# A change to a kernel

A Trainium2 kernel in Tile for eight cores. Each change is traced through the code before it is run; then its result is given, and at the end why.

## The inputs

From the reference program:

~~~python
kernel_name = 'mk_recurrent_d1_jaxref_r4_e9a0b2'
~~~

The reference program's inputs, by name, type and shape, before any split over the cores:

~~~text
L0_attn_x: bfloat16 [4, 1024, 256]
L0_attn_W_in: bfloat16 [8, 1024, 256]
L0_attn_conv_w: bfloat16 [8, 512, 4]
L0_attn_conv_b: bfloat16 [8, 512]
L0_attn_W_x: bfloat16 [8, 48, 512]
L0_attn_W_dt: bfloat16 [8, 512, 16]
L0_attn_b_dt: bfloat16 [8, 512]
L0_attn_A_log: bfloat16 [8, 512, 16]
L0_attn_D_par: bfloat16 [8, 512]
L0_attn_W_out: bfloat16 [8, 256, 512]
L0_ffn_Wr: bfloat16 [256, 8]
L0_ffn_W1: bfloat16 [8, 256, 1024]
L0_ffn_b1: bfloat16 [8, 1024]
L0_ffn_W2: bfloat16 [8, 1024, 256]
L0_ffn_b2: bfloat16 [8, 256]
~~~

## The kernel

This version passes the check below.

~~~python
from collections import deque
from contextlib import ExitStack
from concourse import mybir, bass
from concourse.libnrt import get_dma_mask_from_physical, logical_to_physical_core_id, PhysicalAddress
from concourse.masks import make_identity
BF = mybir.dt.bfloat16
F = mybir.dt.float32
ACT = mybir.ActivationFunctionType
OP = mybir.AluOpType
POOL = mybir.EngineType.Pool
DEPTH, T, TC, NCH = 8, 1024, 512, 2
NS = 16
FMAX = 3.4028234663852886e38
LIM = 1048576.0
XLIM = 1e24
MANUAL = {mybir.EngineType.Activation, mybir.EngineType.PE}
def input_shard_spec():
    row = ("core_a", "core_b")
    return {
        "L0_attn_x": (row, None, None),
        "L0_attn_conv_w": (None, "hbm", None),
        "L0_attn_conv_b": (None, "hbm"),
        "L0_attn_W_dt": (None, "hbm", None),
        "L0_attn_b_dt": (None, "hbm"),
        "L0_attn_A_log": (None, "hbm", None),
        "L0_attn_D_par": (None, "hbm"),
    }
def kernel(tc, ins, outs):
    nc = tc.nc
    V, S, G, PE, SY = nc.vector, nc.scalar, nc.gpsimd, nc.tensor, nc.sync
    I = {k[3:]: v for k, v in ins.items()}
    I = {k.replace("attn_", "").replace("ffn_", ""): v for k, v in I.items()}
    out = outs[0]
    hs = SY.partition_id() % 2
    hv = V.partition_id() % 2
    with ExitStack() as st:
        cst = st.enter_context(tc.sbuf_pool(name="cst", bufs=1))
        dram = st.enter_context(tc.tile_pool(name="dr", bufs=1, space=bass.MemoryType.DRAM))
        ps = st.enter_context(tc.psum_pool(name="ps", bufs=2))
        psb = st.enter_context(tc.psum_pool(name="psb", bufs=4))
        psy = st.enter_context(tc.psum_pool(name="psy", bufs=1))
        def cl_tile(shape, dt, name):
            return ps.tile(shape, dt, name=name, tag="cl")
        idb = cst.tile([128, 128], BF, name="idb")
        make_identity(nc, idb[:])
        idf = cst.tile([128, 128], F, name="idf")
        make_identity(nc, idf[:])
        onec = cst.tile([128, 1], BF, name="onec")
        V.memset(onec[:], 1.0)
        ones = cst.tile([1, 128], BF, name="ones")
        V.memset(ones[:], 1.0)
        pown = cst.tile([1, NCH, TC], F, name="pown")
        ppar = cst.tile([1, NCH, TC], F, name="ppar")
        x32 = cst.tile([128, 2, T], F, name="x32")
        xb = cst.tile([128, 2, 3 + T], BF, name="xb")
        xto = cst.tile([128, 4, 256], BF, name="xto")
        gate = cst.tile([128, 4, 256], BF, name="gate")
        acc = cst.tile([128, 4, 256], F, name="acc")
        xob = cst.tile([128, 2, 4, 128], BF, name="xob")
        oh = cst.tile([128, 4, 8], F, name="oh")
        b1c = cst.tile([128, 8, 8], F, name="b1c")
        ur = cst.tile([128, NCH, 2, TC], BF, name="ur")
        yr = cst.tile([128, NCH, 2, TC], BF, name="yr")
        dB_d = [dram.tile([128 * 8193], BF, name=f"dB_d{i}") for i in range(2)]
        C_d = [dram.tile([16, TC], BF, name=f"C_d{i}") for i in range(2)]
        every = dram.tile([128, NCH, 8, 512], BF, name="every")
        def full(d, r):
            return d[0:128 * r].rearrange("(k r) -> k r", r=r)
        def diag(d, r):
            return d[:].rearrange("(k r) -> k r", r=r + 1)[:, 0:r].rearrange("k (n m) -> k n m", m=128)[:, :, 0]
        rt = st.enter_context(tc.sbuf_pool(name="rt", bufs=1))
        wt = st.enter_context(tc.sbuf_pool(name="wt", bufs=2))
        w1p = st.enter_context(tc.sbuf_pool(name="w1p", bufs=1))
        cc = st.enter_context(tc.collective(replica_groups=[list(range(8))], shared_outs=[ur[:], yr[:], every[:], ppar[:]], sems=8))
        def exchange(dst, src, sem):
            for arm in tc.SwitchCoreId([POOL], n=128):
                pd = logical_to_physical_core_id(arm.logical ^ 1, 0, trn_type="TRN2")
                mask = get_dma_mask_from_physical(arm.pa.phys, pd)
                pa = PhysicalAddress.from_phys(pd)
                cc.remote_dma(dst, src, remote_sem=sem, pid=pa.pnc, routing_id=pa.rid, dma_engine_mask=mask)
            cc.wait_inc(sem, bin(mask).count("1"), acquire=[dst])
        def prep_load(l):
            wi = w1p.tile([128, 4, 256], BF, name="wi")
            for j in range(2):
                SY.dma_start(wi[:, j, :], I["W_in"][l, bass.ds(hs * 256 + j * 128, 128), :])
                SY.dma_start(wi[:, 2 + j, :], I["W_in"][l, bass.ds(hs * 256 + 512 + j * 128, 128), :])
            cw = w1p.tile([128, 2, 4], BF, name="cw")
            SY.dma_start(cw[:], I["conv_w"][l].rearrange("(b p) r -> p b r", p=128))
            al = w1p.tile([128, 2, 16], BF, name="al")
            SY.dma_start(al[:], I["A_log"][l].rearrange("(b p) r -> p b r", p=128))
            vec = w1p.tile([128, 3, 2], BF, name="vec")
            for j, nm in enumerate(("conv_b", "b_dt", "D_par")):
                SY.dma_start(vec[:, j, :], I[nm][l].rearrange("(b p) -> p b", p=128))
            wd = w1p.tile([128, 2, 16], BF, name="wd")
            SY.dma_start(wd[:], I["W_dt"][l].rearrange("(b p) r -> p b r", p=128))
            wo = w1p.tile([128, 2, 2, 256], BF, name="wo")
            wx = w1p.tile([48, 2, 256], BF, name="wx")
            for s in range(2):
                off = hs * 256 if s == 0 else hs * (-256) + 256
                SY.dma_start(wx[:, s, :], I["W_x"][l, :, bass.ds(off, 256)])
                for db in range(2):
                    SY.dma_start(wo[:, db, s, :], I["W_out"][l, db * 128:(db + 1) * 128, bass.ds(off, 256)])
            return wi, cw, al, vec, wd, wo, wx
        def prep(l, W, loads):
            wi, cw, al, vec, wd, wo, wx = loads
            bias = wt.tile([128, 2, 2], F, name="bias")
            V.tensor_copy(bias[:], vec[:, 0:2, :])
            W["bias"] = bias
            dcw = w1p.tile([128, 8, 128], BF, name="dcw")
            for b in range(2):
                G.tensor_tensor(dcw[:, 4 * b:4 * b + 4], idb[:].unsqueeze(1).to_broadcast([128, 4, 128]), cw[:, b, :].unsqueeze(2).to_broadcast([128, 4, 128]), OP.mult)
            A = wt.tile([128, 2, NS], F, name="A")
            S.activation(A[:], al[:], ACT.Exp)
            V.tensor_scalar(A[:], A[:], -1.0, None, OP.mult)
            W["A"] = A
            dD = wt.tile([128, 2, 128], BF, name="dD")
            G.tensor_tensor(dD[:], idb[:].unsqueeze(1).to_broadcast([128, 2, 128]), vec[:, 2, :].unsqueeze(2).to_broadcast([128, 2, 128]), OP.mult)
            W["dD"] = dD
            yield 1
            wxt = wt.tile([128, 4, 49], BF, name="wxt")
            V.memset(wxt[:, :, 48:49], 1.0)
            p = cl_tile([128, 4, 48], BF, "p_wx")
            for q in range(4):
                PE.transpose(p[:, q, :], wx[:, q // 2, (q % 2) * 128:(q % 2 + 1) * 128], idb[0:48, 0:48])
            S.activation(wxt[:, :, 0:48], p[:], ACT.Copy)
            W["wxt"] = wxt
            yield 1
            wdt = wt.tile([16, 2, 128], BF, name="wdt")
            p = cl_tile([16, 2, 128], BF, "p_wd")
            for cb in range(2):
                PE.transpose(p[:, cb, :], wd[:, cb, :], idb[:])
            S.activation(wdt[:], p[:], ACT.Copy)
            W["wdt"] = wdt
            yield 1
            wz = wt.tile([128, 2, 2, 128], BF, name="wz")
            p = cl_tile([128, 2, 2, 128], BF, "p_wz")
            for db in range(2):
                for cb in range(2):
                    PE.transpose(p[:, db, cb, :], wi[:, 2 + cb, db * 128:(db + 1) * 128], idb[:])
            S.activation(wz[:], p[:], ACT.Copy)
            W["wz"] = wz
            yield 1
            wk = wt.tile([128, 2, 2, 4, 128], BF, name="wk")
            for db in range(2):
                for cb in range(2):
                    p = cl_tile([128, 4, 128], F, "p_wk")
                    for k in range(4):
                        PE.matmul(p[:, k, :], wi[:, cb, db * 128:(db + 1) * 128], dcw[:, cb * 4 + k, :], start=True, stop=True)
                    S.activation(wk[:, db, cb], p[:], ACT.Copy)
                    yield 1
            W["wk"] = wk
            wot = wt.tile([128, 4, 2, 128], BF, name="wot")
            p = cl_tile([128, 4, 2, 128], BF, "p_wo")
            for q in range(4):
                for db in range(2):
                    PE.transpose(p[:, q, db, :], wo[:, db, q // 2, (q % 2) * 128:(q % 2 + 1) * 128], idb[:])
                if q == 1:
                    yield 1
            S.activation(wot[:], p[:], ACT.Copy)
            W["wot"] = wot
            yield 1
        def router():
            xo32 = rt.tile([128, 2, 4, 128], F, name="xo32")
            for db in range(2):
                V.tensor_copy(xo32[:, db].rearrange("p (c b) k -> p c (b k)", b=2), x32[:, db, :].rearrange("p (c h k) -> p c h k", h=2, k=256)[:, :, bass.ds(hv, 1), :].squeeze(2))
            G.tensor_copy(xob[:], xo32[:])
            wr32 = rt.tile([128, 2, 8], F, name="wr32")
            V.tensor_copy(wr32[:], wr[:])
            pl = cl_tile([128, 4, 8], F, "pl")
            for c in range(4):
                for db in range(2):
                    PE.matmul(pl[:, c, :], xo32[:, db, c, :], wr32[:, db, :], start=(db == 0), stop=(db == 1))
            lg = rt.tile([128, 4, 8], F, name="lg")
            V.tensor_copy(lg[:], pl[:])
            mx = rt.tile([128, 4], F, name="mx")
            V.reduce_max(mx[:], lg[:], axis=mybir.AxisListType.X)
            mxb = mx[:].unsqueeze(2).to_broadcast([128, 4, 8])
            yield 1
            sh = rt.tile([128, 4, 8], F, name="sh")
            V.tensor_tensor(sh[:], lg[:], mxb, OP.subtract)
            S.activation(sh[:], sh[:], ACT.Exp)
            sm = rt.tile([128, 4], F, name="sm")
            V.reduce_sum(sm[:], sh[:], axis=mybir.AxisListType.X)
            pm = rt.tile([128, 4], F, name="pm")
            V.reciprocal(pm[:], sm[:])
            rank = rt.tile([128, 4, 8], F, name="rank")
            for e in range(8):
                V.memset(rank[:, :, e], float(8 - e))
            V.tensor_tensor(oh[:], lg[:], mxb, OP.is_ge)
            V.tensor_tensor(oh[:], oh[:], rank[:], OP.mult)
            V.reduce_max(mx[:], oh[:], axis=mybir.AxisListType.X)
            V.tensor_tensor(oh[:], oh[:], mxb, OP.is_equal)
            V.tensor_tensor(oh[:], oh[:], pm[:].unsqueeze(2).to_broadcast([128, 4, 8]), OP.mult)
            yield 1
            pb = cl_tile([128, 8, 8], BF, "pb")
            for fb in range(8):
                PE.transpose(pb[:, fb, :], b1r[:, fb * 128:(fb + 1) * 128], idb[0:8, 0:8])
            V.tensor_copy(b1c[:], pb[:])
            yield 1
        with ExitStack() as s1:
            p1 = s1.enter_context(tc.sbuf_pool(name="p1", bufs=1))
            xt = p1.tile([128, 8, 256], BF, name="xt")
            for q in range(2):
                SY.dma_start(xt[:, 4 * q:4 * q + 4, :], I["x"][0].rearrange("(t p) d -> p t d", p=128)[:, 4 * q:4 * q + 4, :])
            loads0 = prep_load(0)
            wr = rt.tile([128, 2, 8], BF, name="wr")
            SY.dma_start(wr[:], I["Wr"][:, :].rearrange("(b p) e -> p b e", p=128))
            b1r = rt.tile([8, 1024], BF, name="b1r")
            SY.dma_start(b1r[:], I["b1"][:, :])
            z = p1.tile([128, 4096], BF, name="zeros")
            G.memset(z[:], 0.0)
            for d in dB_d:
                for hh in range(2):
                    SY.dma_start(full(d, 8192)[:, hh * 4096:(hh + 1) * 4096], z[:])
            st6 = p1.tile([128, 8, 6], F, name="st6")
            mv = p1.tile([128, 8, 2], F, name="mv")
            for t in range(8):
                V.bn_stats(st6[:, t, :], xt[:, t, :])
                V.bn_aggr(mv[:, t, :], st6[:, t, :])
            rstd = p1.tile([128, 8], F, name="rstd")
            V.tensor_scalar(rstd[:], mv[:, :, 1], 1e-5, None, OP.add)
            S.activation(rstd[:], rstd[:], ACT.Ln)
            S.activation(rstd[:], rstd[:], ACT.Exp, scale=-0.5)
            xn = p1.tile([128, 8, 256], F, name="xn")
            for t in range(8):
                V.tensor_scalar(xn[:, t, :], xt[:, t, :], mv[:, t, 0:1], rstd[:, t:t + 1], OP.subtract, OP.mult)
            V.memset(xb[:, :, 0:3], 0.0)
            for q in range(2):
                for db in range(2):
                    pt = cl_tile([128, 512], F, "pt")
                    for j in range(4):
                        PE.transpose(pt[:, j * 128:(j + 1) * 128], xn[:, 4 * q + j, db * 128:(db + 1) * 128], idf[:])
                    S.activation(xb[:, db, 3 + q * 512:3 + (q + 1) * 512], pt[:], ACT.Copy)
                    V.tensor_copy(x32[:, db, q * 512:(q + 1) * 512], pt[:])
            V.tensor_copy(xto[:].rearrange("p (c b) d -> p c b d", b=2), xt[:].rearrange("p (c h b) d -> p c h b d", h=2, b=2)[:, :, bass.ds(hv, 1), :, :].squeeze(2))
            Ws = {0: {}}
            for _ in prep(0, Ws[0], loads0):
                pass
        apool = st.enter_context(tc.sbuf_pool(name="apool", bufs=7))
        hpool = st.enter_context(tc.sbuf_pool(name="hpool", bufs=5))
        ctp = st.enter_context(tc.sbuf_pool(name="ctp", bufs=5))
        qp = st.enter_context(tc.sbuf_pool(name="qp", bufs=3))
        cl = st.enter_context(tc.sbuf_pool(name="cl", bufs=2))
        c1 = st.enter_context(tc.sbuf_pool(name="c1", bufs=1))
        def pre(l, c, W, R):
            i = l * NCH + c
            t0 = c * TC
            R["W"] = W
            u = cl.tile([128, 2, TC], BF, name="u")
            px = [cl_tile([128, TC], F, f"px{cb}") for cb in range(2)]
            for cb in range(2):
                for k in range(4):
                    for db in range(2):
                        PE.matmul(px[cb][:], W["wk"][:, db, cb, k, :], xb[:, db, t0 + k:t0 + k + TC], start=(k == 0 and db == 0), stop=(k == 3 and db == 1))
                    if k == 1 or (k == 3 and cb == 0):
                        yield 1
            for cb in range(2):
                S.activation(u[:, cb], px[cb][:], ACT.Silu, bias=W["bias"][:, 0, cb:cb + 1])
            V.tensor_scalar(u[:], u[:], LIM, None, OP.min)
            exchange(ur[:, c], u[:], cc.sems[c])
            R["u"] = u
            hold[0] = 1
            yield 1
            zs = cl.tile([128, 2, TC], BF, name="zs")
            pz = [cl_tile([128, TC], F, f"pz{cb}") for cb in range(2)]
            for cb in range(2):
                for db in range(2):
                    PE.matmul(pz[cb][:], W["wz"][:, db, cb, :], xb[:, db, 3 + t0:3 + t0 + TC], start=(db == 0), stop=(db == 1))
                if cb == 0:
                    yield 1
            for cb in range(2):
                S.activation(zs[:, cb], pz[cb][:], ACT.Silu)
            hold[0] = 0
            R["zs"] = zs
            yield 4
            us = [u[:, 0, :], u[:, 1, :], ur[:, c, 0, :], ur[:, c, 1, :]]
            pd = cl_tile([49, TC], F, "pd")
            for q in range(4):
                PE.matmul(pd[:], W["wxt"][:, q, :], us[q], start=(q == 0), stop=(q == 3))
            xd = c1.tile([49, TC], BF, name="xd")
            V.tensor_scalar(xd[:], pd[:], LIM, -LIM, OP.min, OP.max)
            cd, dd = C_d[i % 2], dB_d[i % 2]
            SY.dma_start(cd[:], xd[32:48, :])
            pbt = cl_tile([128, 4, NS], F, "pbt")
            for kb in range(4):
                for q in range(4):
                    PE.matmul(pbt[:, kb, :], us[q][:, kb * 128:(kb + 1) * 128], W["wxt"][:, q, 16:32], start=(q == 0), stop=(q == 3))
                if kb == 1:
                    yield 1
            bt = c1.tile([128, 4, NS], BF, name="bt")
            V.tensor_scalar(bt[:], pbt[:], LIM, -LIM, OP.min, OP.max)
            SY.dma_start(diag(dd, 8192), bt[:].rearrange("p b n -> p (b n)"))
            dB0 = qp.tile([128, 4, 4, 128], BF, name="dB")
            V.tensor_tensor(dB0[:], idb[:].unsqueeze(1).unsqueeze(1).to_broadcast([128, 4, 4, 128]), bt[:, :, 0:4].unsqueeze(3).to_broadcast([128, 4, 4, 128]), OP.mult)
            yield 1
            dl = cl.tile([128, 2, TC], BF, name="dl")
            pdt = [cl_tile([128, TC], F, f"pdt{cb}") for cb in range(2)]
            for cb in range(2):
                PE.matmul(pdt[cb][:], W["wdt"][:, cb, :], xd[0:16, :], start=True, stop=True)
            for cb in range(2):
                S.activation(dl[:, cb], pdt[cb][:], ACT.Softplus, bias=W["bias"][:, 1, cb:cb + 1])
            R["dB"] = [dB0]
            R["cb"] = []
            for q in range(4):
                if q > 0:
                    dB = qp.tile([128, 4, 4, 128], BF, name="dB")
                    SY.dma_start(dB[:], full(dd, 8192).rearrange("p (b n m) -> p b n m", n=16, m=128)[:, :, 4 * q:4 * q + 4, :])
                    R["dB"].append(dB)
                ct = qp.tile([128, 4, TC], BF, name="cbt")
                SY.dma_start(ct[:], cd[4 * q:4 * q + 4, :].unsqueeze(0).to_broadcast([128, 4, TC]))
                R["cb"].append(ct)
            yield 1
            du = c1.tile([128, 2, TC], BF, name="du")
            V.tensor_tensor(du[:], dl[:], u[:], OP.mult)
            R["dl"] = dl
            yield 1
            pT = cl_tile([128, 2, 4, 128], BF, "pT")
            for cb in range(2):
                for kb in range(4):
                    PE.transpose(pT[:, cb, kb, :], du[:, cb, kb * 128:(kb + 1) * 128], idb[:])
            duT = cl.tile([128, 2, 4, 128], BF, name="duT")
            S.activation(duT[:], pT[:], ACT.Copy)
            R["duT"] = duT
            yield 1
            yield 1
            xa = c1.tile([49, TC], BF, name="xa")
            S.activation(xa[:], xd[:], ACT.Abs)
            pm_ = cl_tile([1, TC], F, "pmass")
            for cb in range(2):
                PE.matmul(pm_[:], onec[:], zs[:, cb, :], start=(cb == 0), stop=False)
            PE.matmul(pm_[:], onec[0:49], xa[:], start=False, stop=True)
            if l == 0:
                S.activation(pown[:, c, :], pm_[:], ACT.Copy)
            else:
                ms = c1.tile([1, TC], F, name="ms")
                S.activation(ms[:], pm_[:], ACT.Copy)
                G.tensor_tensor(pown[:, c, :], pown[:, c, :], ms[:], OP.add)
            if l == DEPTH - 1:
                exchange(ppar[:, c], pown[:, c], cc.sems[6 + c])
            yield 1
        def post(l, c, R):
            W, py = R["W"], R["py"]
            t0 = c * TC
            yg = c1.tile([128, 2, TC], BF, name="yg")
            for cb in range(2):
                V.scalar_tensor_tensor(yg[:, cb], R["zs"][:, cb], LIM, py[:, cb], OP.min, OP.mult)
            exchange(yr[:, c], yg[:], cc.sems[2 + c])
            yield 4
            ys = [yg[:, 0, :], yg[:, 1, :], yr[:, c, 0, :], yr[:, c, 1, :]]
            po = [cl_tile([128, TC], F, f"po{db}") for db in range(2)]
            for db in range(2):
                for q in range(4):
                    PE.matmul(po[db][:], W["wot"][:, q, db, :], ys[q], start=(q == 0), stop=(q == 3))
                V.tensor_tensor(x32[:, db, t0:t0 + TC], po[db][:], x32[:, db, t0:t0 + TC], OP.add)
                if l < DEPTH - 1:
                    V.tensor_scalar(xb[:, db, 3 + t0:3 + t0 + TC], x32[:, db, t0:t0 + TC], XLIM, -XLIM, OP.min, OP.max)
                yield 1 if db == 0 else 2
        def moe_load(e):
            w1 = c1.tile([128, 2, 1024], BF, name="w1")
            w2 = c1.tile([128, 8, 256], BF, name="w2")
            b2 = c1.tile([1, 256], BF, name="b2")
            SY.dma_start(w1[:], I["W1"][e].rearrange("(b p) f -> p b f", p=128))
            SY.dma_start(w2[:], I["W2"][e].rearrange("(b p) f -> p b f", p=128))
            SY.dma_start(b2[:], I["b2"][e:e + 1, :])
            return w1, w2, b2
        def moe(e, loads):
            w1, w2, b2 = loads
            h = c1.tile([128, 8, 512], BF, name="h")
            for fb in range(8):
                ph = cl_tile([128, 512], F, "ph")
                for db in range(2):
                    PE.matmul(ph[:], w1[:, db, fb * 128:(fb + 1) * 128], xob[:, db].rearrange("p c k -> p (c k)"), start=(db == 0), stop=(db == 1))
                S.activation(h[:, fb, :], ph[:], ACT.Gelu, bias=b1c[:, fb, e:e + 1])
                hold[0] = 1 if fb < 7 else 0
                yield 1
            for c in range(4):
                po = cl_tile([128, 256], F, "po")
                for fb in range(8):
                    PE.matmul(po[:], h[:, fb, c * 128:(c + 1) * 128], w2[:, fb, :], start=(fb == 0), stop=False)
                    if fb == 3:
                        yield 1
                PE.matmul(po[:], ones[:], b2[:], start=False, stop=True)
                if e == 0:
                    V.tensor_scalar(acc[:, c, :], po[:], oh[:, c, e:e + 1], None, OP.mult)
                else:
                    V.scalar_tensor_tensor(acc[:, c, :], po[:], oh[:, c, e:e + 1], acc[:, c, :], OP.mult, OP.add)
                yield 1
            if e == 7:
                S.activation(gate[:], acc[:], ACT.Silu)
        def final(c):
            t0 = c * TC
            xf = c1.tile([128, 2, 256], F, name="xf")
            V.tensor_copy(xf[:], x32[:, :, t0:t0 + TC].rearrange("p b (h k) -> p b h k", h=2)[:, :, bass.ds(hv, 1), :].squeeze(2))
            init = 0.0 if c == 0 else pown[:, c - 1, TC - 1:TC]
            V.tensor_tensor_scan(pown[:, c, :], pown[:, c, :], ppar[:, c, :], init, OP.max, OP.max)
            ok = c1.tile([1, 256], BF, name="ok")
            V.tensor_scalar(ok[:].unsqueeze(1), pown[:, c, :].rearrange("p (h k) -> p h k", h=2)[:, bass.ds(hv, 1), :], 0.99 * LIM, None, OP.is_lt)
            pk = cl_tile([128, 2], F, "pk")
            for b in range(2):
                PE.matmul(pk[:, b:b + 1], ok[:, b * 128:(b + 1) * 128], onec[0:1], start=True, stop=True)
            keep = c1.tile([128, 2], F, name="keep")
            V.tensor_copy(keep[:], pk[:])
            yield 1
            pf = cl_tile([128, 2, 256], F, "pf")
            for b in range(2):
                for db in range(2):
                    PE.transpose(pf[:, b, db * 128:(db + 1) * 128], xf[:, db, b * 128:(b + 1) * 128], idf[:])
            s = c1.tile([128, 2, 256], F, name="sfin")
            V.tensor_scalar(s[:], pf[:], FMAX, -FMAX, OP.min, OP.max)
            o = c1.tile([128, 512], BF, name="o")
            for b in range(2):
                V.scalar_tensor_tensor(s[:, b], s[:, b], keep[:, b:b + 1], gate[:, 2 * c + b, :], OP.mult, OP.mult)
            V.tensor_tensor(o[:], s[:].rearrange("p b d -> p (b d)"), xto[:, 2 * c:2 * c + 2, :].rearrange("p b d -> p (b d)"), OP.add)
            inc = cc.remote_dma_broadcast_einops(every[:, c], o[:], remote_sem=cc.sems[4 + c], repeat="R p f -> S p R f")
            cc.wait_inc(cc.sems[4 + c], inc, acquire=[every[:, c]])
            for b in range(4):
                for hh in range(2):
                    (SY if hh == 0 else S).dma_start(out[b, t0 + 256 * hh:t0 + 256 * hh + 256, :].rearrange("(b p) d -> p b d", p=128), every[:, c, 2 * b + hh, :].rearrange("p (b d) -> p b d", b=2))
            yield 1
        hold = [0]
        class Side:
            def __init__(self, *gens):
                self.q, self.wait = deque(gens), 0
            def step(self):
                if self.wait > 0:
                    self.wait -= 1
                    return False
                while self.q:
                    d = next(self.q[0], None)
                    if d is None:
                        self.q.popleft()
                        continue
                    self.wait = d - 1
                    return True
                return False
            def drain(self):
                while self.q:
                    self.wait = 0
                    self.step()
        n = DEPTH * NCH
        LA, LAG, LB, NSTEP = 12, 8, 2, 32
        Rs = {0: {}}
        order = [(q, cb, j) for q in range(4) for cb in range(2) for j in range(4)]
        def emit_exp(i, s):
            R = Rs[i]
            q, cb, j = order[s]
            if j % 2 == 0:
                R.setdefault("a", {})[s // 2] = apool.tile([128, 2, TC], F, name="a")
            S.activation(R["a"][s // 2][:, j % 2, :], R["dl"][:, cb, :], ACT.Exp, scale=R["W"]["A"][:, cb, 4 * q + j:4 * q + j + 1])
        def emit_b(i, s):
            R = Rs[i]
            q, cb, j = order[s]
            bp = psb.tile([128, TC], F, name="bp")
            for kb in range(4):
                PE.matmul(bp[:, kb * 128:(kb + 1) * 128], R["duT"][:, cb, kb, :], R["dB"][q][:, kb, j, :], start=True, stop=True)
            R.setdefault("bs", {})[s] = bp
        def emit_y(i, s):
            R = Rs[i]
            q, cb, j = order[s]
            if s == 0:
                R["py"] = psy.tile([128, 2, TC], F, name="py")
            py = R["py"]
            if q == 0 and j == 0:
                PE.matmul(py[:, cb, :], R["W"]["dD"][:, cb, :], R["u"][:, cb, :], start=True, stop=False)
            PE.matmul(py[:, cb, :], idb[:], R["ct"].pop(s), start=False, stop=(q == 3 and j == 3))
        with tc.manual_schedule(engines=MANUAL):
            Side(pre(0, 0, Ws[0], Rs[0])).drain()
            exp_at, y_q = [0, 0], deque()
            hc = ml = None
            b_at = [0, 0]
            moe_at = {2 * e + 1: e for e in range(7)} | {14: 7}
            def advance_exp(i, s, most):
                while most > 0:
                    ei, es = exp_at
                    if ei >= n or ei * NSTEP + es > i * NSTEP + s + LA or ei not in Rs or "dl" not in Rs[ei]:
                        return
                    emit_exp(ei, es)
                    es += 1
                    exp_at[:] = [ei, es] if es < NSTEP else [ei + 1, 0]
                    most -= 1
            def advance_b(i, s):
                while b_at[0] * NSTEP + b_at[1] <= i * NSTEP + s + LB:
                    bi, bs = b_at
                    if bi >= n or bi not in Rs or "duT" not in Rs[bi]:
                        return
                    emit_b(bi, bs)
                    bs += 1
                    b_at[:] = [bi, bs] if bs < NSTEP else [bi + 1, 0]
            for i in range(n):
                l, c = divmod(i, NCH)
                chain, fill = [], []
                if i > 0:
                    def late(i=i):
                        yield LAG + 1
                        while any(a == i - 1 for a, _ in y_q):
                            yield 1
                        yield from post(*divmod(i - 1, NCH), Rs[i - 1])
                    chain.append(late())
                if i == 0:
                    fill.append(router())
                if c == 0 and l + 1 < DEPTH:
                    Ws[l + 1] = {}
                    fill.append(prep(l + 1, Ws[l + 1], prep_load(l + 1)))
                if i + 1 in moe_at:
                    ml = moe_load(moe_at[i + 1])
                if i in moe_at:
                    fill.append(moe(moe_at[i], mloads))
                mloads = ml
                if i + 1 < n:
                    ln, cn = divmod(i + 1, NCH)
                    Rs[i + 1] = {}
                    chain.append(pre(ln, cn, Ws[ln], Rs[i + 1]))
                if i == n - 1:
                    chain.append(final(0))
                chain, fill = Side(*chain), Side(*fill)
                if c == 0 and l + 1 < DEPTH:
                    fill.wait = 3
                new = cl.tile([128, 2, NS], F, name="hc")
                for s in range(NSTEP):
                    q, cb, j = order[s]
                    if not hold[0]:
                        advance_exp(i, s, 3 if s == 0 and i == 0 else 2)
                    while exp_at[0] < i or exp_at[0] == i and exp_at[1] <= s:
                        advance_exp(i, s, 1)
                    if s == NSTEP - 1:
                        chain.drain()
                        fill.drain()
                    R = Rs[i]
                    advance_b(i, s)
                    if j % 2 == 0:
                        H = hpool.tile([128, 2, TC], BF, name="H")
                    init = 0.0 if c == 0 else hc[:, cb, 4 * q + j:4 * q + j + 1]
                    V.tensor_tensor_scan(H[:, j % 2, :], R["a"][s // 2][:, j % 2, :], R["bs"].pop(s)[:], init, OP.mult, OP.add)
                    if j % 2 == 1:
                        R["a"].pop(s // 2)
                        if c < NCH - 1:
                            G.tensor_copy(new[:, cb, 4 * q + j - 1:4 * q + j + 1], H[:, :, TC - 1])
                        ct = ctp.tile([128, 2, TC], BF, name="ct")
                        G.tensor_tensor(ct[:], H[:], R["cb"][q][:, j - 1:j + 1, :], OP.mult)
                        R.setdefault("ct", {})
                        for k in range(2):
                            R["ct"][s - 1 + k] = ct[:, k, :]
                            y_q.append((i, s - 1 + k))
                    most = 2
                    while y_q and most > 0:
                        yi, ys_ = y_q[0]
                        if i * NSTEP + s - (yi * NSTEP + ys_) < LAG or (ys_ < 4 and yi == i and s < LAG + 3):
                            break
                        y_q.popleft()
                        emit_y(yi, ys_)
                        most -= 1
                    if s < NSTEP - 1:
                        busy = chain.step()
                        if not busy or s % 3 == 0:
                            fill.step()
                hc = new
            while y_q:
                emit_y(*y_q.popleft())
            Side(post(DEPTH - 1, 1, Rs[n - 1]), final(1)).drain()
~~~

## The check

Each version is built for the chip and then run in the instruction-level simulator with its race detector on. The run must end, and the outputs must be finite and agree with the reference within bounds. A version can fail by a data race, a semaphore race, a deadlock, NaN or inf, wrong values, a read of memory that it has not written, or a refusal by the build. The simulator fills memory that was never written with NaN and refuses most reads of bytes that still belong to an earlier tile. Tile gives a tile its slot at its first write; tiles of one tag take their slots in the order in which the code first writes them, while other ready work may be reordered; a deadlock over slots is found when the kernel is built.

## Change 1, to the kernel above

~~~diff
--- before.py
+++ after.py
@@ -71,6 +71,7 @@
         rt = st.enter_context(tc.sbuf_pool(name="rt", bufs=1))
         wt = st.enter_context(tc.sbuf_pool(name="wt", bufs=2))
         w1p = st.enter_context(tc.sbuf_pool(name="w1p", bufs=1))
+        wt3 = st.enter_context(tc.sbuf_pool(name="wt3", bufs=3))
         cc = st.enter_context(tc.collective(replica_groups=[list(range(8))], shared_outs=[ur[:], yr[:], every[:], ppar[:]], sems=8))
         def exchange(dst, src, sem):
             for arm in tc.SwitchCoreId([POOL], n=128):
@@ -113,7 +114,7 @@
             S.activation(A[:], al[:], ACT.Exp)
             V.tensor_scalar(A[:], A[:], -1.0, None, OP.mult)
             W["A"] = A
-            dD = wt.tile([128, 2, 128], BF, name="dD")
+            dD = wt3.tile([128, 2, 128], BF, name="dD")
             G.tensor_tensor(dD[:], idb[:].unsqueeze(1).to_broadcast([128, 2, 128]), vec[:, 2, :].unsqueeze(2).to_broadcast([128, 2, 128]), OP.mult)
             W["dD"] = dD
             yield 1
@@ -149,7 +150,7 @@
                     S.activation(wk[:, db, cb], p[:], ACT.Copy)
                     yield 1
             W["wk"] = wk
-            wot = wt.tile([128, 4, 2, 128], BF, name="wot")
+            wot = wt3.tile([128, 4, 2, 128], BF, name="wot")
             p = cl_tile([128, 4, 2, 128], BF, "p_wo")
             for q in range(4):
                 for db in range(2):
@@ -237,7 +238,7 @@
             for _ in prep(0, Ws[0], loads0):
                 pass
         apool = st.enter_context(tc.sbuf_pool(name="apool", bufs=7))
-        hpool = st.enter_context(tc.sbuf_pool(name="hpool", bufs=5))
+        hpool = st.enter_context(tc.sbuf_pool(name="hpool", bufs=7))
         ctp = st.enter_context(tc.sbuf_pool(name="ctp", bufs=5))
         qp = st.enter_context(tc.sbuf_pool(name="qp", bufs=3))
         cl = st.enter_context(tc.sbuf_pool(name="cl", bufs=2))
@@ -248,19 +249,19 @@
             R["W"] = W
             u = cl.tile([128, 2, TC], BF, name="u")
             px = [cl_tile([128, TC], F, f"px{cb}") for cb in range(2)]
-            for cb in range(2):
-                for k in range(4):
-                    for db in range(2):
+            for db in range(2):
+                for cb in range(2):
+                    for k in range(4):
                         PE.matmul(px[cb][:], W["wk"][:, db, cb, k, :], xb[:, db, t0 + k:t0 + k + TC], start=(k == 0 and db == 0), stop=(k == 3 and db == 1))
-                    if k == 1 or (k == 3 and cb == 0):
+                    if db == 0 or cb == 0:
                         yield 1
             for cb in range(2):
                 S.activation(u[:, cb], px[cb][:], ACT.Silu, bias=W["bias"][:, 0, cb:cb + 1])
+            R["u"] = u
+            hold[0] = 1
+            yield 1
             V.tensor_scalar(u[:], u[:], LIM, None, OP.min)
             exchange(ur[:, c], u[:], cc.sems[c])
-            R["u"] = u
-            hold[0] = 1
-            yield 1
             zs = cl.tile([128, 2, TC], BF, name="zs")
             pz = [cl_tile([128, TC], F, f"pz{cb}") for cb in range(2)]
             for cb in range(2):
@@ -277,28 +278,28 @@
             pd = cl_tile([49, TC], F, "pd")
             for q in range(4):
                 PE.matmul(pd[:], W["wxt"][:, q, :], us[q], start=(q == 0), stop=(q == 3))
-            xd = c1.tile([49, TC], BF, name="xd")
-            V.tensor_scalar(xd[:], pd[:], LIM, -LIM, OP.min, OP.max)
-            cd, dd = C_d[i % 2], dB_d[i % 2]
-            SY.dma_start(cd[:], xd[32:48, :])
+            xd = cl.tile([49, TC], BF, name="xd")
+            R["xd"] = xd
             pbt = cl_tile([128, 4, NS], F, "pbt")
             for kb in range(4):
                 for q in range(4):
                     PE.matmul(pbt[:, kb, :], us[q][:, kb * 128:(kb + 1) * 128], W["wxt"][:, q, 16:32], start=(q == 0), stop=(q == 3))
                 if kb == 1:
                     yield 1
+            V.tensor_scalar(xd[:], pd[:], LIM, -LIM, OP.min, OP.max)
+            cd, dd = C_d[i % 2], dB_d[i % 2]
+            SY.dma_start(cd[:], xd[32:48, :])
+            yield 1
             bt = c1.tile([128, 4, NS], BF, name="bt")
             V.tensor_scalar(bt[:], pbt[:], LIM, -LIM, OP.min, OP.max)
             SY.dma_start(diag(dd, 8192), bt[:].rearrange("p b n -> p (b n)"))
-            dB0 = qp.tile([128, 4, 4, 128], BF, name="dB")
-            V.tensor_tensor(dB0[:], idb[:].unsqueeze(1).unsqueeze(1).to_broadcast([128, 4, 4, 128]), bt[:, :, 0:4].unsqueeze(3).to_broadcast([128, 4, 4, 128]), OP.mult)
-            yield 1
             dl = cl.tile([128, 2, TC], BF, name="dl")
             pdt = [cl_tile([128, TC], F, f"pdt{cb}") for cb in range(2)]
             for cb in range(2):
                 PE.matmul(pdt[cb][:], W["wdt"][:, cb, :], xd[0:16, :], start=True, stop=True)
             for cb in range(2):
                 S.activation(dl[:, cb], pdt[cb][:], ACT.Softplus, bias=W["bias"][:, 1, cb:cb + 1])
+            dB0 = c1.tile([128, 4, 4, 128], BF, name="dB0")
             R["dB"] = [dB0]
             R["cb"] = []
             for q in range(4):
@@ -313,7 +314,7 @@
             du = c1.tile([128, 2, TC], BF, name="du")
             V.tensor_tensor(du[:], dl[:], u[:], OP.mult)
             R["dl"] = dl
-            yield 1
+            V.tensor_tensor(dB0[:], idb[:].unsqueeze(1).unsqueeze(1).to_broadcast([128, 4, 4, 128]), bt[:, :, 0:4].unsqueeze(3).to_broadcast([128, 4, 4, 128]), OP.mult)
             pT = cl_tile([128, 2, 4, 128], BF, "pT")
             for cb in range(2):
                 for kb in range(4):
@@ -323,12 +324,15 @@
             R["duT"] = duT
             yield 1
             yield 1
+        def mass(l, c, R):
             xa = c1.tile([49, TC], BF, name="xa")
-            S.activation(xa[:], xd[:], ACT.Abs)
+            S.activation(xa[:], R["xd"][:], ACT.Abs)
+            yield 1
             pm_ = cl_tile([1, TC], F, "pmass")
             for cb in range(2):
-                PE.matmul(pm_[:], onec[:], zs[:, cb, :], start=(cb == 0), stop=False)
+                PE.matmul(pm_[:], onec[:], R["zs"][:, cb, :], start=(cb == 0), stop=False)
             PE.matmul(pm_[:], onec[0:49], xa[:], start=False, stop=True)
+            yield 2
             if l == 0:
                 S.activation(pown[:, c, :], pm_[:], ACT.Copy)
             else:
@@ -348,13 +352,15 @@
             yield 4
             ys = [yg[:, 0, :], yg[:, 1, :], yr[:, c, 0, :], yr[:, c, 1, :]]
             po = [cl_tile([128, TC], F, f"po{db}") for db in range(2)]
-            for db in range(2):
-                for q in range(4):
-                    PE.matmul(po[db][:], W["wot"][:, q, db, :], ys[q], start=(q == 0), stop=(q == 3))
-                V.tensor_tensor(x32[:, db, t0:t0 + TC], po[db][:], x32[:, db, t0:t0 + TC], OP.add)
-                if l < DEPTH - 1:
-                    V.tensor_scalar(xb[:, db, 3 + t0:3 + t0 + TC], x32[:, db, t0:t0 + TC], XLIM, -XLIM, OP.min, OP.max)
-                yield 1 if db == 0 else 2
+            for db in range(3):
+                if db < 2:
+                    for q in range(4):
+                        PE.matmul(po[db][:], W["wot"][:, q, db, :], ys[q], start=(q == 0), stop=(q == 3))
+                if db > 0:
+                    V.tensor_tensor(x32[:, db - 1, t0:t0 + TC], po[db - 1][:], x32[:, db - 1, t0:t0 + TC], OP.add)
+                    if l < DEPTH - 1:
+                        V.tensor_scalar(xb[:, db - 1, 3 + t0:3 + t0 + TC], x32[:, db - 1, t0:t0 + TC], XLIM, -XLIM, OP.min, OP.max)
+                yield 1
         def moe_load(e):
             w1 = c1.tile([128, 2, 1024], BF, name="w1")
             w2 = c1.tile([128, 8, 256], BF, name="w2")
@@ -380,6 +386,7 @@
                     if fb == 3:
                         yield 1
                 PE.matmul(po[:], ones[:], b2[:], start=False, stop=True)
+                yield 1
                 if e == 0:
                     V.tensor_scalar(acc[:, c, :], po[:], oh[:, c, e:e + 1], None, OP.mult)
                 else:
@@ -467,6 +474,7 @@
             Side(pre(0, 0, Ws[0], Rs[0])).drain()
             exp_at, y_q = [0, 0], deque()
             hc = ml = None
+            ploads = prep_load(1)
             b_at = [0, 0]
             moe_at = {2 * e + 1: e for e in range(7)} | {14: 7}
             def advance_exp(i, s, most):
@@ -489,6 +497,7 @@
             for i in range(n):
                 l, c = divmod(i, NCH)
                 chain, fill = [], []
+                fill.append(mass(l, c, Rs[i]))
                 if i > 0:
                     def late(i=i):
                         yield LAG + 1
@@ -500,11 +509,13 @@
                     fill.append(router())
                 if c == 0 and l + 1 < DEPTH:
                     Ws[l + 1] = {}
-                    fill.append(prep(l + 1, Ws[l + 1], prep_load(l + 1)))
+                    fill.insert(0, prep(l + 1, Ws[l + 1], ploads))
+                elif c == 1 and l + 2 < DEPTH:
+                    ploads = prep_load(l + 2)
                 if i + 1 in moe_at:
                     ml = moe_load(moe_at[i + 1])
                 if i in moe_at:
-                    fill.append(moe(moe_at[i], mloads))
+                    fill.insert(0, moe(moe_at[i], mloads))
                 mloads = ml
                 if i + 1 < n:
                     ln, cn = divmod(i + 1, NCH)
@@ -513,8 +524,6 @@
                 if i == n - 1:
                     chain.append(final(0))
                 chain, fill = Side(*chain), Side(*fill)
-                if c == 0 and l + 1 < DEPTH:
-                    fill.wait = 3
                 new = cl.tile([128, 2, NS], F, name="hc")
                 for s in range(NSTEP):
                     q, cb, j = order[s]
~~~

### Trace

1. The diff, hunk by hunk.
 - New pool `wt3`, bufs=3. `dD` and `wot` move into it from `wt` (bufs=2).
 - `hpool` goes from 5 to 7.
 - `pre`: the conv loop becomes db outer, cb, k, with new yields. `R["u"]` and `hold[0] = 1` come before the clamp and the exchange on `sems[c]`.
 - `xd` moves from `c1` to `cl` (bufs=2). Its write from `pd` follows the `pbt` matmuls, with a new yield.
 - `dB0` moves from tag `dB` of `qp` to `c1`, and is written after `du`. A yield goes.
 - The tail of `pre` becomes `mass`, run as fill with `Rs[i]`, with yields around `pm_`.
 - `post`: a three-trip loop, V reads one step later. `moe`: a yield between the last matmul and the V read.
 - `prep_load` is issued one iteration earlier. Fill order: `prep` or `moe`, then `mass`, then `router`. `fill.wait = 3` goes.

2. Space, bytes per partition: cst about 40384, rt 6720, wt 2×6208=12416, wt3 3×(512+2048)=7680, w1p 7360, apool 28672, hpool 14336, ctp 10240, qp 24576, cl 2×9344=18688, c1 33952. The sum is about 205024. The Trainium skill gives about 208 KiB usable (212992). About 7900 remain, and growth is 4096+2560+1024+4096=11776. `p1` is closed before `apool` opens. It fits on these numbers.

3. Accumulation flags. `start=(k == 0 and db == 0)` is still the first matmul of each `px[cb]`, and `stop=(k == 3 and db == 1)` the last. `px0` and `px1` are interleaved but are separate PSUM tiles; the skill's warning about two open groups concerns one bank and quadrant, and two live tiles do not share a bank. Closed.

4. The main risk is tag `cl`: two PSUM slots, with PE and Activation in code order. A first write hangs if the holder's release needs a later PE instruction, or an Activation instruction queued behind one that needs the stuck tile. Chain steps for i from 1 to 14: s=0 `late`, 1–8 idle, 9 `yg` and exchange, 10–12 idle, 13 `po0`, 14 `po1` and V on `po0`, 15 V on `po1`, 16 px0 db0, 17 px1 db0, 18 px0 db1, 19 px1 db1 and Silu, 20 pz0, 21 pz1 and Silu, 22–24 idle, 25 `pd` and half `pbt`, 26 rest and `xd`, 27 `pdt`, 28 `pT`, 29 yield, 30 end. `y_q` holds nothing of i-1 after s=7, so `late` does not linger. Fill steps at s=0–12, 15, 18, 21–24, 27, 30.

5. Odd i and i=14, `moe` first. `ph` 0–7 fall at s=0–7. c0: half s=8, rest s=9, V s=10. c1: half 11, rest 12, V 15. c2: half 18, rest 21, V 22. c3: half 23, rest 24, V 27. `mass` starts at s=30.
 - s=14: `po1` meets moe's complete c1 tile and complete `po0`. Both are released by V, which is not in `MANUAL`; those reads are ready whatever their place in the code.
 - s=18: does c2's first half hang with `px0` and `px1` live? `px0` had its last matmul in the chain step just before. Its Silu at s=19 has only exps before it on Activation. Those reach at most step 31, pair 15; with seven `a` slots that needs the scan of step 17, whose `bp` was issued with LB=2. Silu frees `px0`. Closed.
 - s=20–21: c2 is half open. `pz0` takes `px1`'s slot after its Silu. `pz1` needs `pz0`'s, freed by the first z Silu, which depends only on `pz0`. Closed.
 - s=25: c3 is complete and its V read needs no later PE work, so `pd` and `pbt` get both slots.

6. Even i from 2 to 12: `prep` step 1 at s=0, `p_wx` 1, `p_wd` 2, `p_wz` 3, four `p_wk` at 4–7, `p_wo` half 8, rest 9. So `p_wo` is closed before `po0` at 13. `mass`: `xa` s=10, `pm_` s=11, `yield 2` skips 12, its copy at s=15. `pm_` is complete over s=13–14, and `po1` can take `po0`'s slot by V. Closed.

7. i=0: the chain is `pre` alone. px at s=0–3, pz 4–5, idle 6–8, `pd` and half `pbt` at 9, where fill also steps (9 % 3 is 0) and writes a `p_wk` tile. `pbt` is half open, so the slot must come from `pd`, whose V read is now emitted at s=10. That read needs only complete `pd` and a free `xd` slot; `xd` now has two and this is the second. V is scheduled by readiness, so it runs and `p_wk` proceeds. `prep` ends near s=17, `mass` uses s=17–20, `router` follows at 21. Its `b1c` and `xob` precede moe at i=1, and `x32` is first changed by `post` at i=1.

8. i=15: `mass(7,1)` finishes by s=4; `final(0)` begins at s=16. `mass(7,0)`, with its exchange into `ppar[:, 0]`, was drained at s=31 of i=14. `final(1)` follows the loop. `sems[6 + c]` is still used once per c, and `ppar` has no reader before `final`.

9. Lifetimes of moved tiles. `xd(i)` is read by `mass(i)`, drained in iteration i; `xd(i+2)` is written in i+1. `zs(i)` is last read by `post(i)` at s=9 of i+1, before `zs(i+2)` at s=21. `dB0(i+1)` is written at s=28 (s=12 for i=0), after the q=0 matmuls of i, issued by s=5. Tag `dB` now gets three tiles per trip in three slots; the last waits for q=3 matmuls that do not depend on it. `R["dB"][0]` is written in the same step, ahead of `duT`, which gates `emit_b`.

10. Weights. `prep(l+1)` now copies `wot` at s=9 of i=2l, while `post(l-1,1)` reads `wot(l-1)` at s=13–14. With two slots the Activation copy would wait on later PE work; with three it takes a free slot. `wk`, `wz`, `wxt`, `wdt` of l-1 were last read in iteration 2l-2, and `A(l-1)` by exps issued earlier. `prep_load(l+2)` comes at i=2l+1, after `prep(l+1)` has drained, so the single `w1p` slots have no later reader.

11. Remote buffers. A peer's `u(l+1,c)` lands in `ur[:, c]` only after it received this core's `yg(l,c)`, which follows scans fed by `bt` and `dl`, hence every `pbt` and `pd` read of `ur`. `yr[:, c]` is overwritten only after the peer received `u(l+1,c)`, which needs `xb` of both db and so every `po` matmul. Reordering in `post` keeps both. The later `u` clamp still precedes the send and `us`.

12. `ploads` is bound to `prep_load(1)` before the loop and to l+2 at each c==1 up to l=5; `mass` gets `Rs[i]` after `pre(i)` drained. Every name exists.

13. No fault remains. The riskiest new access is the i=0, s=9 `p_wk` write while `pd`'s read comes later in the code; it is closed by `V.tensor_scalar(xd[:], pd[:], ...)`, which depends only on finished matmuls. The odd-i s=18 write is closed by `px0` finishing at that step. The forecast is a pass, with residual doubt on slot deadlock and the space margin.

Verdict before the run: it passes the check (chance of passing: 83 in 100).

### Result

The version passed the check.

## Why change 1 passed

A near version deadlocked:

~~~text
concourse.bass_interp.DeadlockException: Deadlock detected!
Tile wxt_2139 (needed by I-2140, InstMemset from kernel.py::121) is waiting for a slot of tag 'wxt' (without tag= or offset=, a tile's tag is its name) of pool 'wt' (bufs=2); all of that tag's slots are held by wxt_265, wxt_684.
Tile dB_538 (needed by I-555, InstTensorTensor from kernel.py::316) is waiting for a slot of tag 'dB' (without tag= or offset=, a tile's tag is its name) of pool 'qp' (bufs=3); all of that tag's slots are held by dB_541, dB_545, dB_549.
[cut]
~~~

From that version to this one:

~~~diff
--- before.py
+++ after.py
@@ -72,4 +72,5 @@
         wt = st.enter_context(tc.sbuf_pool(name="wt", bufs=2))
         w1p = st.enter_context(tc.sbuf_pool(name="w1p", bufs=1))
+        wt3 = st.enter_context(tc.sbuf_pool(name="wt3", bufs=3))
         cc = st.enter_context(tc.collective(replica_groups=[list(range(8))], shared_outs=[ur[:], yr[:], every[:], ppar[:]], sems=8))
         def exchange(dst, src, sem):
@@ -114,5 +115,5 @@
             V.tensor_scalar(A[:], A[:], -1.0, None, OP.mult)
             W["A"] = A
-            dD = wt.tile([128, 2, 128], BF, name="dD")
+            dD = wt3.tile([128, 2, 128], BF, name="dD")
             G.tensor_tensor(dD[:], idb[:].unsqueeze(1).to_broadcast([128, 2, 128]), vec[:, 2, :].unsqueeze(2).to_broadcast([128, 2, 128]), OP.mult)
             W["dD"] = dD
@@ -150,5 +151,5 @@
                     yield 1
             W["wk"] = wk
-            wot = wt.tile([128, 4, 2, 128], BF, name="wot")
+            wot = wt3.tile([128, 4, 2, 128], BF, name="wot")
             p = cl_tile([128, 4, 2, 128], BF, "p_wo")
             for q in range(4):
@@ -299,5 +300,5 @@
             for cb in range(2):
                 S.activation(dl[:, cb], pdt[cb][:], ACT.Softplus, bias=W["bias"][:, 1, cb:cb + 1])
-            dB0 = qp.tile([128, 4, 4, 128], BF, name="dB")
+            dB0 = c1.tile([128, 4, 4, 128], BF, name="dB0")
             R["dB"] = [dB0]
             R["cb"] = []
~~~

In `pre`, `V.tensor_tensor(dB0[:], ...)` now comes after the `SY.dma_start(dB[:], ...)` of q=1 to 3. The code rule decides: a tile takes its slot at its first write, and tiles of one tag are first written in code order. `dB0 = c1.tile([128, 4, 4, 128], BF, name="dB0")` gives the late write its own slot, and the three loaded tiles fill the three slots of tag `dB`.

In the near version `dB0` was a fourth tile of that tag in `qp` (bufs=3). The message shows it: `dB_538`, needed by I-555, an InstTensorTensor, waits while `dB_541`, `dB_545`, `dB_549` hold all the slots. Those are freed only by q≥1 matmuls of `emit_b`. PE is in `MANUAL`, and the q=0 matmuls, which read `dB0`, stand ahead of them. `wxt_2139` is likely downstream: `wxt_265`, likely layer 0's, waits on later matmuls of the stuck PE.

`wot` in `wt3` likely prevents a second cycle, not run alone. With two slots, the s=9 copy on Activation would wait for `post` on PE at s=13 and 14. PE would first wait at s=11 for `xa`, queued on Activation behind that copy.

On a chip. No chip run of this version is shown, and a pass in the simulator leaves that open.

The trace in hindsight. The forecast was right. Step 9 decided it: tag `dB` "now gets three tiles per trip in three slots", with `dB0` written ahead of `duT`. Step 10 gave the reason for the third `wot` slot, though without `xa`, which closes that cycle. No step on which the verdict rests was found false; step 5's "Odd i" should stop at 13, since `moe_at` has no 15, and step 8 treats that trip apart. The space figures recount to 205024 in all and 11776 of growth, and the steps at s=13 to 30 agree with the yields. Step 13 named the s=9 `p_wk` write as riskiest; the near run instead shows `dB0` as the failing place. The pass settles for the build both its doubts, slot deadlock and the space margin.

To carry over. When a tile's first write is moved behind other first writes of its tag, count that tag's slots in the new order. Then ask whether the holders are freed only by instructions that an in-order engine issues after one reading the waiting tile.
